# A change to a kernel

A Trainium2 kernel in raw Bass. Each change is traced through the code before it is run; then its result is given, and at the end why.

## The inputs

From the reference program:

~~~python
kernel_name = 'mk_gnn_preln_d1_gnn_r8_884bc8'
~~~

The reference program's inputs, by name, type and shape:

~~~text
x: float32 [12500, 128]
src: int32 [400000]
dst: int32 [400000]
edge_attr_32: float32 [400000, 32]
edge_weight1: float32 [400000, 1]
node_vec1: float32 [12500, 1]
L0_gnn_w_src: float32 [128, 128]
L0_gnn_b_src: float32 [128]
L0_gnn_w_dst: float32 [128, 128]
L0_gnn_fc_w1: float32 [32, 64]
L0_gnn_fc_b1: float32 [64]
L0_gnn_fc_w2: float32 [64, 64]
L0_gnn_fc_b2: float32 [64]
L0_gnn_fc_w3: float32 [64, 128]
L0_gnn_fc_b3: float32 [128]
L0_gnn_w_sep: float32 [128, 256]
L0_gnn_b_sep: float32 [256]
L0_gnn_alpha_dot: float32 [1, 8, 16]
L0_gnn_w_proj: float32 [128, 128]
L0_gnn_b_proj: float32 [128]
~~~

## The kernel

This version passes the check below. Parts that the changes do not touch are left out, as marked.

~~~python
import concourse.bass as bass
from concourse import mybir
from contextlib import ExitStack
P = 128
N, E, C = 12500, 400000, 128
RAD, FC = 32, 64
H, AH = 8, 16
NB = -(-N // P)
CE = 2 * P
REL_W = CE // 2
ROW_W = REL_W + CE
TE = 2 * CE
SUB = TE // P
NT = -(-E // CE)
G = 16
LAG = 30
NI = -(-(NT + NB - 1) // (2 * G)) * 2 * G
NTILE = NI // 2
NG = NTILE // G
TPAD = NI - NB + 1
EPAD = TPAD * CE
NK = NI // P
STEP = 2 ** (G - 1)
RW = 4
RSRC, RDST, REA = 0, 1, 2
HV = AH + 1
AW = H * HV
EC = E // P
BIG = 1e30
PARTS = 2
FAR = -1e6
SS = 5
NS = E // (SS * P)
NQ = -(-EPAD // TE)
def need(eng, sem, count):
    if isinstance(count, int) and count <= 0:
        return
    eng.wait_ge(sem, count)
def drive(eng, body, total, unroll):
    last = total // unroll - 1
    for j in range(unroll):
        body(0, j)
    with eng.Fori(1, last) as g:
        for j in range(unroll):
            body(g, j)
    for i in range(last * unroll, total):
        body(i // unroll, i % unroll)
def stream(eng, step, last=NG + 2):
    for g in range(last):
        for j in range(G):
            step(g, j)
def gnn_kernel(nc, x, src, dst, edge_attr, edge_weight, w_src, b_src, w_dst, fc_w1, fc_b1, fc_w2, fc_b2,
               fc_w3, fc_b3, w_sep, b_sep, alpha_dot, w_proj, b_proj, attr_t, out):
    f32, i32, bf16, f32r = mybir.dt.float32, mybir.dt.int32, mybir.dt.bfloat16, mybir.dt.float32r
    ALU = mybir.AluOpType
    ACT = mybir.ActivationFunctionType
    ctx = ExitStack()
    def sb(name, shape, dt=f32):
        return ctx.enter_context(nc.sbuf_tensor(name, shape, dt))
    def dram(name, shape, dt=f32):
        return nc.dram_tensor(name, shape, dt, kind="Internal").ap()
    def column(v):
        return v.rearrange("(p a) -> p a", a=1)
    def spread(v, n):
        return bass.AP(tensor=v.tensor, offset=v.offset, ap=[[0, n], [1, v.shape[0]]])
    def flat(v):
        return v.rearrange("t e -> (t e)")
# ... lines 68 to 83 left out
    with ctx:
# ... lines 85 to 110 left out
        z_ps = ctx.enter_context(nc.psum_tensor("z_ps", [P, 2, 512], f32))
        xT_ps = ctx.enter_context(nc.psum_tensor("xT_ps", [P, 512], f32))
        a_ps = ctx.enter_context(nc.psum_tensor("a_ps", [P, 512], f32))
        v_ps = ctx.enter_context(nc.psum_tensor("v_ps", [P, 512], f32))
        sc_ps = ctx.enter_context(nc.psum_tensor("sc_ps", [P, 512], f32))
        rad_ps = ctx.enter_context(nc.psum_tensor("rad_ps", [P, 2, 512], f32))
        PS = [z_ps[:, 0]] + [v[:, :] for v in (xT_ps, a_ps, v_ps, sc_ps)] + [z_ps[:, 1], rad_ps[:, 0], rad_ps[:, 1]]
        node_stage = ctx.enter_context(ExitStack())
        xs = node_stage.enter_context(nc.sbuf_tensor("xs", [P, NB, C], f32))
        wnode = node_stage.enter_context(nc.sbuf_tensor("wnode", [P, 2 * C], f32))
        bsrc = node_stage.enter_context(nc.sbuf_tensor("bsrc", [P, C], f32))
        XA, XZ = 32, 64
        s_x = [node_stage.enter_context(nc.semaphore(f"x_in{n}")) for n in range(3)]
        s_w = node_stage.enter_context(nc.semaphore("node_weights_in"))
        dst_next = node_stage.enter_context(nc.sbuf_tensor("dst_next", [P, EC + 1], f32))
        far = node_stage.enter_context(nc.sbuf_tensor("far", [1, EPAD - E], f32))
        zeros = node_stage.enter_context(nc.sbuf_tensor("zeros", [1, EPAD - E], f32))
        firsts = node_stage.enter_context(nc.sbuf_tensor("firsts", [1, NT - 1], f32))
        s_est = node_stage.enter_context(nc.semaphore("edges_stored"))
        tail = N - (NB - 1) * P
        with ExitStack() as part, nc.Block() as block:
            def tb(name, shape, dt=f32):
                return part.enter_context(nc.sbuf_tensor(name, shape, dt))
            def ts(name):
                return part.enter_context(nc.semaphore(name))
# ... lines 136 to 193 left out
            def _(act):
                act.dma_start(wnode[:, 0:C], w_src).then_inc(s_w, 16)
                act.dma_start(wnode[:, C:2 * C], w_dst).then_inc(s_w, 16)
                act.dma_start(bsrc[:, :], spread(b_src, P)).then_inc(s_w, 16)
                act.wait_ge(s_v, 1)
                act.dma_start(xs[0:tail, NB - 1, :], x[(NB - 1) * P:N, :]).then_inc(s_x[2], 16)
                act.wait_ge(s_ein, 16)
                act.dma_start(xs[:, 0:XA, :], x[0:XA * P, :].rearrange("(b p) c -> p b c", p=P)).then_inc(s_x[0], 16)
            @block.tensor
            def _(pe):
                pe.wait_ge(s_v, 4)
                pe.matmul(count_ps[0:1, 0:1], lhsT=steps_down[:, :], rhs=ones[:, :], start=True, stop=True).then_inc(s_p, 1)
        with ExitStack() as part, nc.Block() as block:
            def tb(name, shape, dt=f32):
                return part.enter_context(nc.sbuf_tensor(name, shape, dt))
            def ts(name):
                return part.enter_context(nc.semaphore(name))
# ... lines 211 to 236 left out
            def one_field(v):
                return v[0:E].rearrange("(t s p) -> t p s", s=SS, p=P)
            def subtiles(v):
                return v[0:E].rearrange("(t s p) f -> t p s f", s=SS, p=P)
# ... lines 241 to 274 left out
            def _(pool):
                flag = pool.value_load(unsorted[0:1, 0:1], min_val=0, max_val=1)
                with pool.If(flag == 1):
# ... lines 278 to 281 left out
                    for n, moving, n_digit, n_ops, free, loaded, vec, prod, (scat, go) in loops:
                        if not moving:
                            continue
                        with pool.Fori(0, NS) as t:
                            for s in range(SS):
# ... lines 287 to 289 left out
                                if n == 0:
                                    pool.indirect_dma_start(records_by_low[0:E], at, keys[:, s], None).then_inc(scat[0], 16)
                                    pool.indirect_dma_start(attrs_by_low[0:E], at, moved[:, s], None).then_inc(scat[1], 16)
                                else:
                                    for m, (f, to) in enumerate(kept):
                                        pool.indirect_dma_start(to[0:E].rearrange("(e a) -> e a", a=1), at,
                                                                keys[:, s, f:f + 1], None).then_inc(scat[m], 16)
                                    pool.indirect_dma_start(attrs[0:E], at, moved[:, s], None).then_inc(scat[3], 16)
                            for scattered in scat:
                                pool.wait_ge(scattered, 16 * SS * (t + 1))
# ... lines 300 to 326 left out
                                def done(ins, k):
                                    ins.then_inc(vec, 1)
                                    dve.wait_ge(vec, (t * SS + s) * n_ops + k)
# ... lines 330 to 368 left out
        with ExitStack() as part, nc.Block() as block:
            def tb(name, shape, dt=f32):
                return part.enter_context(nc.sbuf_tensor(name, shape, dt))
            def ts(name):
                return part.enter_context(nc.semaphore(name))
            S = 7
# ... lines 375 to 435 left out
            RS, CI = 10, 7
# ... lines 437 to 440 left out
            def prepass_at(b, d):
                return (b - d) // S if b >= d and (b - d) % S == 0 and (b - d) // S < NK else None
            n_loads = 4 + 8 + 1 + 2 * H + 4
            @block.sync
            def _(sp):
# ... lines 446 to 462 left out
                def store_nodes(b):
                    sp.wait_ge(s_src, b + 1)
                    sp.dma_start(msg_src[P * b:P * (b + 1), :], src_out[:, b % S]).then_inc(s_nst[b % S], 16)
                    sp.wait_ge(s_p1, b + 1)
                    sp.dma_start(msg_dst[b], dst_parts[:, b % S].rearrange("p n c -> p (n c)").bitcast(f32)).then_inc(s_nst[b % S], 16)
                def store_rows(k):
                    u = k % 2
                    rows = slice(P * k, P * (k + 1))
                    sp.wait_ge(s_eg[u], 16 * (k // 2 + 1))
                    sp.dma_start(edge_rows[rows, REL_W:ROW_W], ea_g[:, u]).then_inc(s_out[u], 16)
                    sp.wait_ge(s_row, RS * (k + 1))
                    sp.dma_start(pen_rows[rows, :], pen[:, u]).then_inc(s_out[u], 16)
                    sp.dma_start(mask_rows[rows, :], mask[:, u]).then_inc(s_out[u], 16)
                    sp.dma_start(edge_rows[rows, 0:REL_W], rel_b[:, u].bitcast(f32)).then_inc(s_out[u], 16)
                    sp.wait_ge(s_idxd, 2 * k + 1)
                    sp.dma_start(idx_rows[8 * k:8 * (k + 1)].rearrange("g p c -> p g c"),
                                 idx_t[:, u].rearrange("p (g c) -> p g c", g=8)).then_inc(s_out[u], 16)
                for b in range(NB):
# ... lines 481 to 487 left out
                    if b == NB - 2:
                        sp.wait_ge(s_line, 16)
                        sp.wait_ge(s_word, 3)
                        sp.dma_start(lines[:, :, 0:NI], per_item.unsqueeze(0)).then_inc(s_line, 16)
                sp.dma_start(pen_rows[NI:NI + 1, :], pen[0:1, 0]).then_inc(s_out[0], 16)
                sp.wait_ge(s_pens, 4)
# ... lines 494 to 500 left out
            def _(pool):
# ... lines 502 to 505 left out
                def gather_rows(k):
# ... lines 507 to 513 left out
                    at = bass.IndirectOffsetOnAxis(ap=chunk_c[:, k:k + 1], axis=0)
                    pool.indirect_dma_start(drow[:, u, 1:CE + 1], None, dst_s, at).then_inc(s_dg[u], 16)
                    pool.indirect_dma_start(drow[:, u, 0:1], None, flat(dst_s).rearrange("(e a) -> e a", a=1),
                                            bass.IndirectOffsetOnAxis(ap=prev_c[:, k:k + 1], axis=0)).then_inc(s_dg[u], 16)
                    pool.indirect_dma_start(src_g[:, u], None, src_s, at).then_inc(s_sg[u], 16)
                    pool.indirect_dma_start(ea_g[:, u], None, ea_s, at).then_inc(s_eg[u], 16)
                for k in range(NK):
                    gather_rows(k)
# ... lines 522 to 531 left out
                def moments(a, z):
                    for b in range(a, z):
                        dve.bn_stats(stats[:, b, :], xs[:, b, :]).then_inc(s_bn, 1)
# ... lines 535 to 616 left out
                def src_rows(b):
                    dve.wait_ge(s_mm, b + 1)
                    need(dve, s_nst[b % S], 32 * (b // S))
                    dve.tensor_tensor(src_out[:, b % S], PS[2 + b % 2][:, 0:C], bsrc[:, :], ALU.add).then_inc(s_src, 1)
                def second_part(b):
                    dve.wait_ge(s_p0, b + 1)
                    dve.tensor_tensor(dst_parts[:, b % S, 1], PS[4 + b % 2][:, 0:C], dst_parts[:, b % S, 0], ALU.subtract).then_inc(s_p1, 1)
# ... lines 624 to 652 left out
                def indices(k):
                    u = k % 2
                    dve.wait_ge(s_turn, k + 1)
                    need(dve, s_out[u], 80 * (k // 2))
                    dve.tensor_copy(idx_t[:, u].rearrange("p (i r) -> p i r", r=2),
                                    turned_ps[u][:, 0:CE].rearrange("p (r i) -> p i r", r=2)).then_inc(s_idxd, 1)
                    dve.tensor_copy(rel_tab[:, CE * k:CE * (k + 1)].rearrange("p (i r) -> p i r", r=2),
                                    turned_ps[u][:, CE:2 * CE].rearrange("p (r i) -> p i r", r=2)).then_inc(s_idxd, 1)
# ... lines 661 to 679 left out
                def by_group(v):
                    return v.rearrange("o (g n) -> o g n", n=G)
# ... lines 682 to 695 left out
                def norm(b):
                    need(act, s_hT, b - 1)
                    act.activation(h[:, b % 2, :], xs[:, b, :], ACT.Relu, bias=shift[:, b:b + 1], scale=rstd[:, b:b + 1]).then_inc(s_h, 1)
                def copy_hT(b):
                    act.wait_ge(s_hT, b + 1)
                    need(act, s_mm, b - 1)
                    act.activation(hT[:, b % 2, :], PS[b % 2][:, 0:C], ACT.Copy).then_inc(s_hTs, 1)
                def first_part(b):
                    act.wait_ge(s_mm, b + 1)
                    need(act, s_nst[b % S], 32 * (b // S))
                    act.activation(dst_parts[:, b % S, 0], PS[4 + b % 2][:, 0:C], ACT.Copy).then_inc(s_p0, 1)
# ... lines 707 to 737 left out
                def transpose(b):
                    pe.wait_ge(s_h, b + 1)
                    need(pe, s_hTs, b - 1)
                    pe.transpose(PS[b % 2][:, 0:C], h[:, b % 2, :], ident[:, :]).then_inc(s_hT, 1)
                def product(b):
                    pe.wait_ge(s_hTs, b + 1)
                    if b == 0:
                        pe.wait_ge(s_ci, 1)
                        pe.wait_ge(s_word, 1)
                    need(pe, s_p1, b - 1)
                    pe.matmul(PS[4 + b % 2][:, 0:C], lhsT=hT[:, b % 2, :], rhs=wnode[:, C:2 * C], start=True, stop=True)
                    pe.matmul(PS[2 + b % 2][:, 0:C], lhsT=hT[:, b % 2, :], rhs=wnode[:, 0:C], start=True, stop=True).then_inc(s_mm, 1)
                def turn(k):
                    u = k % 2
                    need(pe, s_idxd, 2 * (k - 1))
                    pe.wait_ge(s_row, RS * k + 4)
                    for r in range(2):
                        pe.transpose(turned_ps[u][:, r * P:(r + 1) * P], src_f[:, u, r * P:(r + 1) * P], ident[:, :])
                    for r in range(2):
                        last = pe.transpose(turned_ps[u][:, CE + r * P:CE + (r + 1) * P], rel[:, u, r * P:(r + 1) * P], ident[:, :])
                    last.then_inc(s_turn, 1)
# ... lines 759 to 779 left out
        with ExitStack() as part, nc.Block() as block:
            def tb(name, shape, dt=f32):
                return part.enter_context(nc.sbuf_tensor(name, shape, dt))
            def ts(name):
                return part.enter_context(nc.semaphore(name))
            U, R, V = 4, 4, 32
            KS = 21
            AHEAD = U - 1
            UA = 8
            AHEAD_A = UA - 1
            NPAIR = NTILE // 2
# ... lines 791 to 836 left out
            s_soft = ts("softmax_steps")
            s_x1, s_x2, s_exp, s_wp, s_wT = ts("ends_by_head"), ts("carries_by_row"), ts("exp_done"), ts("weights_turned"), ts("weights_by_edge")
            s_fp = ts("factor_product")
            s_apart = ts("places_apart")
            def there(t):
                return not isinstance(t, int) or 0 <= t < NTILE
            def group(n):
                return not isinstance(n, int) or 0 <= n < NG
            def later(g, j, d):
                return g + (j + d) // G, (j + d) % G
            def edges(v):
                return v.rearrange("(t i) e -> t (i e)", i=2)
# ... lines 849 to 852 left out
            def _(sp):
                at = {}
                to_come = {}
                def steer_to(g, j):
                    half = j % (G // 2)
                    if half == 0:
                        at["word"] = sp.value_load(steer[0:1, bass.ds(2 * g + j // (G // 2), 1)], min_val=0, max_val=NB * STEP - 1)
                        at["block"] = at["word"] // STEP
                        for m in range(1, 2 * half):
                            at["block"] = at["block"] + (at["word"] // 2 ** (m - 1)) % 2
                    out = []
                    for i in range(2):
                        m = 2 * half + i
                        if m:
                            at["block"] = at["block"] + (at["word"] // 2 ** (m - 1)) % 2
                        at["block"] = nc.s_assert_within(sp.snap(at["block"]), 0, NB - 1, skip_runtime_bounds_check_because="there are NB blocks")
                        chunk = nc.s_assert_within(2 * (G * g + j) + i - at["block"], 0, TPAD - 1,
                                                   skip_runtime_bounds_check_because="the numbers of an item's chunk and block add up to its own")
                        out.append((chunk, at["block"]))
                    return out
                def load_attr(g, j, attr_v):
                    t = G * g + j
                    u = t % UA
                    items = steer_to(g, j)
                    if t >= UA and t % 2 == 0:
                        need(sp, s_z1, (t - UA) // 2 + 1)
                    rows = slice(2 * RAD * (j % 2), 2 * RAD * (j % 2 + 1))
                    for i, (c, b) in enumerate(items):
                        sp.dma_start(attr[rows, 2 * (u // 2) + i], attr_v[bass.ds(c, 1)].rearrange("o f e -> (o f) e")).then_inc(s_attr[u // 2], 16)
                    to_come[t] = [b for c, b in items]
                def load(g, j):
                    t = G * g + j
                    u = j % U
                    k = t // 2
                    need(sp, s_D, t - U + 1)
                    for i, b in enumerate(to_come.pop(t)):
                        sp.dma_start(win[:, u, i].rearrange("p n c -> p (n c)").bitcast(f32),
                                     msg_dst[bass.ds(b, 1)].rearrange("o p c -> p (o c)")).then_inc(s_rows[k % 2], 16)
                    if t % 2 == 0:
                        need(sp, s_rads, k - 1)
                        sp.dma_start(rows_bc[:, k % 2].rearrange("p i w -> p (i w)"),
                                     edge_rows.rearrange("(k i) w -> k (i w)", i=4)[bass.ds(k, 1), :].broadcast_to((P, 4 * ROW_W))).then_inc(s_rows[k % 2], 16)
                def load_masks(n):
                    need(sp, s_soft, KS * n - 1)
                    for a in range(4):
                        rows = slice(32 * a, 32 * (a + 1))
                        sp.dma_start(mask[rows, :],
                                     mask_by_row[bass.ds(n, 1), a].rearrange("o q e -> (o q) e").unsqueeze(1).broadcast_to((4, H, TE))).then_inc(s_pm, 16)
                        sp.dma_start(pen[rows, 0:TE + 1],
                                     pen_by_row[bass.ds(n, 1), a].rearrange("o q e -> (o q) e").unsqueeze(1).broadcast_to((4, H, TE + 1))).then_inc(s_pm, 16)
                    sp.dma_start(row_pen[:, :], row_pens[bass.ds(n, 1), :].broadcast_to((H, 2 * G))).then_inc(s_pm, 16)
                    sp.dma_start(rel_first[:, :], per_item[2:3, :].rearrange("o (n i) -> (o n) i", i=2 * G)[bass.ds(n, 1), 0:1].broadcast_to((H, 1)),
                                 allow_slow_non_contiguous=True).then_inc(s_pm, 16)
                def store(g, j):
                    k = (G * g + j) // 2
                    sp.wait_ge(s_run, 4 * k + 4)
                    sp.dma_start(sums[bass.ds(4 * k, 4)].rearrange("i p c -> p i c"),
                                 run[:, 2 * (k % 2):2 * (k % 2) + 2].rearrange("p n i c -> p (n i) c")).then_inc(s_rst[k % 2], 16)
                def stepper(attr_v):
                    def step(g, j):
                        t = G * g + j
                        if there(t + AHEAD_A):
                            load_attr(*later(g, j, AHEAD_A), attr_v)
                        if there(t + AHEAD):
                            load(*later(g, j, AHEAD))
                        if there(t) and j == 1:
                            if not (isinstance(g, int) and g == 0):
                                sp.wait_ge(s_gath[U - 1], 64 * U * g)
                                sp.dma_start(idx[:, 1], idx_rows[bass.ds(2 * g + 1, 1)].rearrange("o p c -> p (o c)")).then_inc(s_idx[1], 16)
                        if there(t) and j == 9 and group(g + 1):
                            sp.wait_ge(s_gath[U - 1], 64 * U * g + 128)
                            sp.dma_start(idx[:, 0], idx_rows[bass.ds(2 * g + 2, 1)].rearrange("o p c -> p (o c)")).then_inc(s_idx[0], 16)
                        if group(g) and j == 14:
                            load_masks(g)
                        if j % 2 == 0 and there(t - LAG - 1):
                            store(*later(g, j, -LAG - 1))
                    for half in range(2):
                        sp.dma_start(idx[:, half], idx_rows[half]).then_inc(s_idx[half], 16)
# ... lines 931 to 943 left out
            def _(pool):
                def gather(g, j):
                    t = G * g + j
                    u = j % U
                    if j % 8 == 0:
                        pool.wait_ge(s_idx[j // 8], 16 * g + 16)
                    need(pool, s_xT, t - U + 1)
                    pool.sem_inc(s_go, 1)
                    for s in range(SUB):
                        at = SUB * (j % 8) + s
                        pool.indirect_dma_start(gath[:, u, s], None, msg_src,
                                                bass.IndirectOffsetOnAxis(ap=idx[:, j // 8, at:at + 1], axis=0)).then_inc(s_gath[u], 16)
                stream(pool, gather, NG)
            @block.vector
            def _(dve):
                def soft(n, j):
# ... lines 960 to 986 left out
                    elif j == 8:
# ... lines 988 to 990 left out
                        dve.tensor_tensor(carried[:, :, :], rad_ps[:, 1, X2:X2 + 2 * G].rearrange("p (w n) -> p w n", n=G),
                                          sel[:, :].unsqueeze(1).broadcast_to((P, 2, G)), ALU.mult).then_inc(s_soft, 1)
                        dve.wait_ge(s_soft, k + 12)
                        dve.tensor_reduce(carry_in[:, :], carried[:, :, :], mybir.AxisListType.X, ALU.add).then_inc(s_soft, 1)
# ... lines 995 to 1011 left out
                        dve.wait_ge(s_fp, n + 1)
                        dve.tensor_scalar(factor[:, :], rad_ps[:, 1, XF:XF + H], 1.0, None, ALU.add).then_inc(s_soft, 1)
                def scale_rad(g, j):
                    t = G * g + j
                    k = t // 2
                    dve.wait_ge(s_rad, k + 1)
                    dve.scalar_tensor_tensor(rads[:, j % 4:j % 4 + 2].rearrange("p n (i e) -> p (n i) e", i=2),
                                             rad_ps[:, :, :].rearrange("p n (i e) -> p (n i) e", i=2), b3[:, :],
                                             rows_bc[:, k % 2, :, REL_W:ROW_W], ALU.add, ALU.mult).then_inc(s_rads, 1)
                def mark(g, j):
                    a = G * g + j
                    u = j % 4
                    if a + LAG - 2 >= NTILE:
                        need(dve, s_agg, a - 2)
                    dve.tensor_tensor(hot[:, u:u + 2].rearrange("p n s q -> p (n s) q"), iota_row[:, :].unsqueeze(1).broadcast_to((P, 2 * SUB, P)),
                                      rel_tab[:, bass.ds(SUB * a, 2 * SUB)].unsqueeze(2).broadcast_to((P, 2 * SUB, P)), ALU.is_equal).then_inc(s_hot, 1)
                def weigh(g, j):
                    a = G * g + j
                    u = j % 4
                    if a + LAG - 1 >= NTILE:
                        need(dve, s_agg, a - 2)
                        if j == 0:
                            dve.wait_ge(s_wT, g + 1)
                    slot = G * (g % 2) + j
                    for n in range(2):
                        at = 32 * ((j + n) % 4) + H * (j // 4)
                        last = dve.tensor_tensor(wval[:, u + n], vals[:, slot + n],
                                                 wT[:, :, at:at + H].unsqueeze(3).broadcast_to((P, SUB, H, HV)), ALU.mult)
                    last.then_inc(s_wv, 1)
                def accumulate(g, j):
                    a = G * g + j
                    r = j % R
                    dve.wait_ge(s_agg, a + 1)
                    if j % 2:
                        need(dve, s_run, 2 * a)
                    before = run[:, (j - 1) % R, 1]
                    if j == 0:
                        dve.wait_ge(s_soft, KS * g + KS)
                        dve.tensor_tensor(rescaled[:, :].rearrange("p (h k) -> p h k", h=H), before.rearrange("p (h k) -> p h k", h=H),
                                          factor[:, :].unsqueeze(2).broadcast_to((P, H, HV)), ALU.mult).then_inc(s_clear, 1)
                        dve.wait_ge(s_clear, g + 2)
                        before = rescaled[:, :]
                    if j % 2 == 0:
                        need(dve, s_rst[r // 2], 16 * (4 * g + j // R))
                    dve.scalar_tensor_tensor(run[:, r, 0], before, keep[:, bass.ds(2 * a, 1)], rad_ps[:, j % 2, 0:AW],
                                             ALU.mult, ALU.add).then_inc(s_run, 1)
                    dve.wait_ge(s_run, 2 * a + 1)
                    dve.scalar_tensor_tensor(run[:, r, 1], run[:, r, 0], keep[:, bass.ds(2 * a + 1, 1)], rad_ps[:, j % 2, AW:2 * AW],
                                             ALU.mult, ALU.add).then_inc(s_run, 1)
                def step(g, j):
                    t = G * g + j
                    if there(t):
                        dve.wait_ge(s_xT, t + 1)
                        if j % 2 == 0:
                            dve.wait_ge(s_rads, t // 2 + 1)
                        dve.tensor_tensor(msgT[:, j % 2], xT_ps[:, :], rads[:, j % 4], ALU.mult).then_inc(s_msg, 1)
                    if group(g - 1) and j == 14:
                        soft(g - 1, j)
                    if j % 2 == 0:
                        if there(t + 2 - LAG):
                            mark(*later(g, j, 2 - LAG))
                        if there(t - LAG):
                            accumulate(*later(g, j, -LAG))
                        if group(g - 1) and j != 14:
                            soft(g - 1, j)
                    else:
                        if there(t - LAG):
                            accumulate(*later(g, j, -LAG))
                        if there(t + 1 - LAG):
                            weigh(*later(g, j, 1 - LAG))
                        if there(t + 1):
                            scale_rad(*later(g, j, 1))
                    if there(t):
                        dve.wait_ge(s_sil, t + 1)
                        dve.scalar_tensor_tensor(sil[:, j % 8], a_ps[:, :], 0.25, sil[:, j % 8], ALU.mult, ALU.add).then_inc(s_al, 1)
                    if j % 2 and group(g - 1):
                        soft(g - 1, j)
                dve.memset(vals[:, :, :, :, AH], 1.0)
                dve.memset(run[:, R - 1, 1], 0.0)
                dve.memset(carry[:, :], -BIG).then_inc(s_clear, 1)
                dve.wait_ge(s_clear, 1)
                scale_rad(0, 0)
                stream(dve, step)
            @block.scalar
            def _(act):
                def first(k):
                    act.wait_ge(s_z1, k + 1)
                    act.activation(h1[:, :, :, :].rearrange("p i r e -> p r i e"), z_ps[:, 0, :].rearrange("p (r i e) -> p r i e", r=2, i=2),
                                   ACT.Silu, bias=b1[:, :]).then_inc(s_h1, 1)
                def second(k):
                    act.wait_ge(s_z2, k + 1)
                    act.activation(h2[:, :], z_ps[:, 1, :], ACT.Silu, bias=b2[:, :]).then_inc(s_h2, 1)
                def measure(g, j):
                    k = (G * g + j) // 2
                    act.wait_ge(s_rows[k % 2], 80 * (k // 2) + 80)
                    act.activation(apart[:, :, :], rows_bc[:, k % 2, :, 0:REL_W].bitcast(bf16), ACT.Square, bias=row_below[:, :]).then_inc(s_apart, 1)
                def prepare_hotT(g, j):
                    act.wait_ge(s_apart, (G * g + j) // 2 + 2)
                    act.activation(hotT[:, j % 4:j % 4 + 2].rearrange("p n (i e) -> p (n i) e", i=2), apart[:, :, :], ACT.Relu, bias=1.0, scale=-1.0).then_inc(s_hotT, 1)
                def copy_values(g, j):
                    t = G * g + j
                    act.wait_ge(s_v, t + 1)
                    act.activation(vals[:, G * (g % 2) + j, :, :, 0:AH], v_ps[:, :].rearrange("p (s h k) -> p s h k", s=SUB, h=H), ACT.Copy).then_inc(s_vout, 1)
                def step(g, j):
                    t = G * g + j
                    if there(t - 1):
                        copy_values(*later(g, j, -1))
                    if j % 2 and there(t + 1):
                        second((t + 1) // 2)
                        prepare_hotT(*later(g, j, 1))
                    if group(g - 1) and j == 12:
                        n = g - 1
                        act.wait_ge(s_wp, n + 1)
                        act.activation(wT[:, :, :].rearrange("p s n -> p (s n)"), v_ps[:, :], ACT.Copy).then_inc(s_wT, 1)
                    if there(t):
                        act.wait_ge(s_a, t + 1)
                        act.activation(sil[:, j % 8], a_ps[:, :], ACT.Silu, bias=ba[:, :]).then_inc(s_sil, 1)
                    if j % 2 and there(t + 3):
                        first((t + 3) // 2)
                    if group(g - 1) and j == 11:
                        n = g - 1
                        act.wait_ge(s_soft, KS * n + 17)
                        act.activation(shifted[:, :], shifted[:, :], ACT.Exp)
                        act.activation(drop[:, :], drop[:, :], ACT.Exp).then_inc(s_exp, 1)
                    if j % 2 == 0 and there(t + 2):
                        measure(*later(g, j, 2))
                act.activation(row_below[:, :], row_number[:, :], ACT.Copy, scale=-1.0).then_inc(s_apart, 1)
                act.wait_ge(s_apart, 1)
                measure(0, 0)
                prepare_hotT(0, 0)
                first(0)
                second(0)
                first(1)
                stream(act, step)
            @block.tensor
            def _(pe):
                def z1(k, r):
                    u = k % (UA // 2)
                    if r == 0:
                        pe.wait_ge(s_attr[u], 64 * (k // (UA // 2)) + 64)
                        need(pe, s_h1, k)
                    product = pe.matmul(z_ps[:, 0, CE * r:CE * (r + 1)], lhsT=w1[:, r], rhs=attr[:, 2 * u:2 * u + 2].rearrange("p i e -> p (i e)"),
                                        start=True, stop=True)
                    if r:
                        product.then_inc(s_z1, 1)
                def z2(k):
                    pe.matmul(z_ps[:, 1, :], lhsT=w2[:, :], rhs=h1[:, :, :, :].rearrange("p i r e -> p (i r e)"), start=True, stop=True).then_inc(s_z2, 1)
                def radial(k):
                    pe.wait_ge(s_h2, k + 1)
                    for n in range(2):
                        rows = slice(FC * n, FC * (n + 1))
                        last = pe.matmul(rad_ps[:, n, :], lhsT=w3[rows, :], rhs=h2[rows, :], start=True, stop=True, tile_position=(FC * n, 0))
                    last.then_inc(s_rad, 1)
                def dst_part(g, j):
                    t = G * g + j
                    if j % 2 == 0:
                        pe.wait_ge(s_hotT, t // 2 + 1)
                    for i in range(2):
                        cols = slice(CE * i, CE * (i + 1))
                        for n in range(PARTS):
                            last = pe.matmul(xT_ps[:, cols], lhsT=win[:, j % U, i, n], rhs=hotT[:, j % 4, cols],
                                             start=(i == 0 and n == 0), stop=False, skip_group_check=True)
                    last.then_inc(s_D, 1)
                def aggregate(g, j):
                    a = G * g + j
                    if j % 2 == 0:
                        pe.wait_ge(s_wv, a // 2 + 1)
                    for i in range(2):
                        for r in range(2):
                            s = 2 * i + r
                            last = pe.matmul(rad_ps[:, j % 2, AW * i:AW * (i + 1)], lhsT=hot[:, j % 4, s], rhs=wval[:, j % 4, s].rearrange("p h k -> p (h k)"),
                                             start=(r == 0), stop=(r == 1))
                    last.then_inc(s_agg, 1)
                def scores(g, w):
                    pe.wait_ge(s_al, G * g + 4 * w + 4)
                    if w == 0:
                        need(pe, s_soft, KS * (g - 1) + 1)
                    for a in range(4):
                        last = pe.matmul(sc_ps[32 * a:32 * a + 32, :], lhsT=adot[:, w], rhs=sil[:, (4 * w + a) % 8], start=(w == 0), stop=(w == 3),
                                         tile_position=(0, 32 * a), skip_group_check=True)
                    last.then_inc(s_sc, 1)
                def soft(n, j):
                    if j == 6:
                        pe.wait_ge(s_soft, KS * n + 5)
                        pe.matmul(rad_ps[0:H, 1, X1:X1 + 2 * G], lhsT=head_of[:, :], rhs=ends[:, :], start=True, stop=True).then_inc(s_x1, 1)
                    elif j == 8:
                        pe.wait_ge(s_soft, KS * n + 9)
                        pe.matmul(rad_ps[:, 1, X2:X2 + G], lhsT=head_of_t[:, :], rhs=carry[:, 0:G], start=True, stop=True)
                        pe.matmul(rad_ps[:, 1, X2 + G:X2 + 2 * G], lhsT=head_of_t[:, :], rhs=carry[:, 19:19 + G], start=True, stop=True).then_inc(s_x2, 1)
                    elif j == 12:
                        pe.wait_ge(s_exp, n + 1)
                        need(pe, s_vout, min(G * (n + 1) + j, NTILE))
                        for s in range(SUB):
                            last = pe.transpose(v_ps[:, s * P:(s + 1) * P], shifted[:, s * P:(s + 1) * P], ident[:, :])
                        last.then_inc(s_wp, 1)
# ... lines 1207 to 1209 left out
                def small_read(n, j):
                    if j in (7, 9, 15):
                        pe.wait_ge(s_soft, KS * n + {7: 7, 9: 12, 15: KS}[j])
                def step(g, j):
                    t = G * g + j
                    q = j % 2
                    if there(t):
                        pe.wait_ge(s_gath[j % U], 64 * (4 * g + j // U) + 64)
                        for s in range(SUB):
                            last = pe.matmul(xT_ps[:, s * P:(s + 1) * P], lhsT=gath[:, j % U, s], rhs=ident[:, :], is_transpose=True,
                                             start=False, stop=True, skip_group_check=True)
                        last.then_inc(s_xT, 1)
                        if there(t // 2 * 2 + 4):
                            z1(t // 2 + 2, q)
                        if q == 0:
                            pe.wait_ge(s_rads, t // 2 + 1)
                    if group(g - 1):
                        small_read(g - 1, j)
                    if there(t - LAG):
                        aggregate(*later(g, j, -LAG))
                    if group(g - 1) and j in (6, 8, 14):
                        soft(g - 1, j)
                    if j % 4 == 0 and there(t - 1):
                        scores(g if j else g - 1, j // 4 - 1 if j else 3)
                    if group(g - 1) and j == 12:
                        soft(g - 1, j)
                    if there(t):
                        pe.wait_ge(s_msg, t + 1)
                        pe.matmul(a_ps[:, :], lhsT=wa[:, :], rhs=msgT[:, q], start=True, stop=True).then_inc(s_a, 1)
                        if q and there(t + 1):
                            need(pe, s_run, 2 * (t - LAG) + 2)
                            radial((t + 1) // 2)
                        need(pe, s_vout, t)
                        if group(g - 1) and j == 12:
                            pe.wait_ge(s_wT, g)
                        for s in range(SUB):
                            last = pe.matmul(v_ps[:, s * P:(s + 1) * P], lhsT=msgT[:, q, s * P:(s + 1) * P], rhs=wv[:, :], start=True, stop=True)
                        last.then_inc(s_v, 1)
                        if q == 0 and there(t + 2):
                            z2(t // 2 + 1)
                        if there(t + 1):
                            dst_part(*later(g, j, 1))
                for r in range(2):
                    z1(0, r)
# ... lines 1254 to 1259 left out
        with ExitStack() as part, nc.Block() as block:
            def tb(name, shape, dt=f32):
                return part.enter_context(nc.sbuf_tensor(name, shape, dt))
            def ts(name):
                return part.enter_context(nc.semaphore(name))
            S, NP, CH = 7, NB // 2, 14
            tail = N - (NB - 1) * P
            rows_x = tb("rows_x", [P, NB, C])
            agg = tb("agg", [P, S, 2, H, HV])
            den, share = tb("den", [P, S, 2, H]), tb("share", [P, S, 2])
            mean, meanT = tb("mean", [P, S, 2, C]), tb("meanT", [P, S, 2, C])
# ... lines 1271 to 1276 left out
            def load_x(eng, c):
                if c < NB // CH - 1:
                    eng.dma_start(rows_x[:, CH * c:CH * (c + 1)], x[P * CH * c:P * CH * (c + 1), :].rearrange("(b p) c -> p b c", p=P)).then_inc(s_x[c % 3], 16)
                else:
                    eng.dma_start(rows_x[:, CH * c:NB - 1], x[P * CH * c:P * (NB - 1), :].rearrange("(b p) c -> p b c", p=P)).then_inc(s_x[c % 3], 16)
                    eng.dma_start(rows_x[0:tail, NB - 1], x[P * (NB - 1):N, :]).then_inc(s_x[c % 3], 16)
            def load_sums(eng, q, i):
                u = q % S
                last = eng.value_load(last_item[0:1, 2 * q + i:2 * q + i + 1], min_val=0, max_val=NI - 1)
                need(eng, s_mean, 2 * (q - S + 1))
                eng.dma_start(agg[:, u, i].rearrange("p h k -> p (h k)"), sums[bass.ds(last, 1)].rearrange("o p c -> p (o c)")).then_inc(s_in[u], 16)
            @block.sync
            def _(sp):
                def store(c):
                    sp.wait_ge(s_fin, CH // 2 * (c + 1))
                    if c < NB // CH - 1:
                        sp.dma_start(out[P * CH * c:P * CH * (c + 1), :].rearrange("(b p) c -> p b c", p=P), rows_x[:, CH * c:CH * (c + 1)]).then_inc(s_out, 16)
                    else:
                        sp.dma_start(out[P * CH * c:P * (NB - 1), :].rearrange("(b p) c -> p b c", p=P), rows_x[:, CH * c:NB - 1]).then_inc(s_out, 16)
                        sp.dma_start(out[P * (NB - 1):N, :], rows_x[0:tail, NB - 1]).then_inc(s_out, 16)
                for q in range(NP):
                    load_sums(sp, q, 0)
                    if q == 1:
                        load_x(sp, 0)
                    if q % S == S - 2 and q > S:
                        store(q // S - 1)
                store(NB // CH - 1)
                sp.wait_ge(s_out, 16 * (NB // CH + 1))
            @block.gpsimd
            def _(pool):
                pool.wait_ge(s_bw, 5)
                for q in range(NP):
                    pair = rows_x[:, 2 * q:2 * q + 2]
                    pool.wait_ge(s_mean, 2 * q + 2)
                    pool.tensor_tensor(shared[:, q % 2], bias_out[:, :].unsqueeze(1).broadcast_to((P, 2, C)),
                                       share[:, q % S].unsqueeze(2).broadcast_to((P, 2, C)), ALU.mult).then_inc(s_bias, 1)
                    pool.wait_ge(s_bias, 2 * q + 1)
                    pool.wait_ge(s_xb, q // (CH // 2) + 1)
                    pool.tensor_tensor(pair, pair, shared[:, q % 2], ALU.add).then_inc(s_bias, 1)
            @block.vector
            def _(dve):
# ... lines 1318 to 1321 left out
                def den_at(q):
                    return 2 * q if q > 1 else q + 1
                def inverse_at(q):
                    return 2 * q + 3 if q < NP - 1 else 2 * NP
                def guard_den(q):
                    dve.wait_ge(s_in[q % S], 32 * (q // S + 1))
                    dve.tensor_scalar(den[:, q % S], agg[:, q % S, :, :, AH], 1e-16, None, ALU.add).then_inc(s_inv, 1)
                def invert(q):
                    dve.wait_ge(s_inv, den_at(q))
                    dve.reciprocal(den[:, q % S], den[:, q % S]).then_inc(s_inv, 1)
                def divide(q):
                    u = q % S
                    dve.wait_ge(s_inv, inverse_at(q))
                    need(dve, s_T, q - S + 1)
                    dve.tensor_tensor(mean[:, u].rearrange("p i (h k) -> p (i h) k", h=H), agg[:, u, :, :, 0:AH].rearrange("p i h k -> p (i h) k"),
                                      den[:, u].rearrange("p i h -> p (i h)").unsqueeze(2).broadcast_to((P, 2 * H, AH)), ALU.mult).then_inc(s_mean, 1)
                    need(dve, s_bias, 2 * (q - S) + 1)
                    dve.tensor_tensor(share[:, u], agg[:, u, :, 0, AH], den[:, u, :, 0], ALU.mult).then_inc(s_mean, 1)
                def finish(q):
                    pair = rows_x[:, 2 * q:2 * q + 2].rearrange("p b c -> p (b c)")
                    dve.wait_ge(s_mm, q + 1)
                    dve.wait_ge(s_bias, 2 * q + 2)
                    dve.tensor_tensor(pair, PS[2 + q % 2][:, 0:2 * C], pair, ALU.add).then_inc(s_fin, 1)
# ... lines 1345 to 1347 left out
                for q in range(NP):
# ... lines 1349 to 1353 left out
                    if q % (CH // 2) == 0:
                        c = q // (CH // 2)
                        chunk = rows_x[:, CH * c:CH * (c + 1)]
                        dve.wait_ge(s_x[c % 3], 16 * (c // 3 + 1) if c < NB // CH - 1 else 16 * (c // 3 + 2))
                        dve.tensor_tensor(chunk, chunk, bproj[:, :].unsqueeze(1).broadcast_to((P, CH, C)), ALU.add).then_inc(s_xb, 1)
                    if q > 1:
                        finish(q - 2)
# ... lines 1361 to 1384 left out
                def turn(q):
                    pe.wait_ge(s_mean, 2 * q + 1)
                    need(pe, s_Ts, q if q > 1 else 0)
                    for i in range(2):
                        last = pe.transpose(PS[q % 2][:, i * P:(i + 1) * P], mean[:, q % S, i], ident[:, :])
                    last.then_inc(s_T, 1)
                def project(q):
                    pe.wait_ge(s_Ts, q + 2)
                    need(pe, s_fin, q - 1)
                    for i in range(2):
                        last = pe.matmul(PS[2 + q % 2][:, i * C:(i + 1) * C], lhsT=meanT[:, q % S, i], rhs=wproj[:, :], start=True, stop=True)
                    last.then_inc(s_mm, 1)
# ... lines 1397 to 1401 left out
_INS = ["x", "src", "dst", "edge_attr_32", "edge_weight1", "L0_gnn_w_src", "L0_gnn_b_src", "L0_gnn_w_dst",
        "L0_gnn_fc_w1", "L0_gnn_fc_b1", "L0_gnn_fc_w2", "L0_gnn_fc_b2", "L0_gnn_fc_w3", "L0_gnn_fc_b3",
        "L0_gnn_w_sep", "L0_gnn_b_sep", "L0_gnn_alpha_dot", "L0_gnn_w_proj", "L0_gnn_b_proj"]
def kernel(**inputs):
# ... lines 1406 to 1411 left out
    for name in _INS:
# ... lines 1413 to 1416 left out
        args.append(nc.dram_tensor(f"in_{name}", a.shape, _mybir.dt.from_np(a.dtype), kind="ExternalInput").ap())
# ... lines 1418 to 1421 left out
    args.append(nc.dram_tensor("in_edge_attr_t", a.shape, _mybir.dt.from_np(a.dtype), kind="ExternalInput").ap())
    out = nc.dram_tensor("out", (N, C), _mybir.dt.float32, kind="ExternalOutput").ap()
# ... lines 1424 to 1427 left out
~~~

## The check

Each version is built for the chip and then run in the instruction-level simulator with its race detector on. The run must end, and the outputs must be finite and agree with the reference within bounds. A version can fail by a data race, a semaphore race, a deadlock, NaN or inf, wrong values, a read of memory that it has not written, or a refusal by the build. The simulator fills memory that was never written with NaN and refuses most reads of bytes that still belong to an earlier tile. The race detector takes semaphore waits and drains, with what follows from them, as order. Queue order serves between TensorE's matmuls and transposes, except in the row-tile case below; on another engine it does not order a compute instruction's write after an earlier compute instruction's read, whatever the distance. It also counts as data races, when nothing orders them, two engines on one PSUM bank and 32-partition quadrant, reads included; two matmuls from different row tiles of one tiling mode into one bank and quadrant; and two Pool instructions in which different Q7 cores both read or both write the same 16 partitions, the cores being counted from each operand's start partition. A wait on an engine's compute instruction covers its earlier compute instructions. Most reads of SBUF or PSUM bytes last written under another tensor's name are refused, padding included.

## Change 1, to the kernel above

~~~diff
--- before.py
+++ after.py
@@ -1033,11 +1033,8 @@
                         if j == 0:
                             dve.wait_ge(s_wT, g + 1)
                     slot = G * (g % 2) + j
-                    for n in range(2):
-                        at = 32 * ((j + n) % 4) + H * (j // 4)
-                        last = dve.tensor_tensor(wval[:, u + n], vals[:, slot + n],
-                                                 wT[:, :, at:at + H].unsqueeze(3).broadcast_to((P, SUB, H, HV)), ALU.mult)
-                    last.then_inc(s_wv, 1)
+                    at = 32 * (j % 4) + H * (j // 4)
+                    dve.tensor_tensor(wval[:, u], vals[:, slot], wT[:, :, at:at + H].unsqueeze(3).broadcast_to((P, SUB, H, HV)), ALU.mult).then_inc(s_wv, 1)
                 def accumulate(g, j):
                     a = G * g + j
                     r = j % R
@@ -1077,10 +1074,10 @@
                     else:
                         if there(t - LAG):
                             accumulate(*later(g, j, -LAG))
-                        if there(t + 1 - LAG):
-                            weigh(*later(g, j, 1 - LAG))
                         if there(t + 1):
                             scale_rad(*later(g, j, 1))
+                    if there(t + 1 - LAG):
+                        weigh(*later(g, j, 1 - LAG))
                     if there(t):
                         dve.wait_ge(s_sil, t + 1)
                         dve.scalar_tensor_tensor(sil[:, j % 8], a_ps[:, :], 0.25, sil[:, j % 8], ALU.mult, ALU.add).then_inc(s_al, 1)
@@ -1174,8 +1171,7 @@
                     last.then_inc(s_D, 1)
                 def aggregate(g, j):
                     a = G * g + j
-                    if j % 2 == 0:
-                        pe.wait_ge(s_wv, a // 2 + 1)
+                    pe.wait_ge(s_wv, a + 1)
                     for i in range(2):
                         for r in range(2):
                             s = 2 * i + r
~~~

### Trace

**Step 1. The diff, hunk by hunk.**
- Hunk 1 (`weigh`): the two-tile loop becomes one `dve.tensor_tensor` per tile. It touches `wval[:, u]`, `vals[:, slot]`, `wT` columns `at:at+H`, and `s_wv`, now +1 per tile.
- Hunk 2 (DVE `step`): `weigh(*later(g, j, 1 - LAG))` leaves the odd branch, runs on every step, and on odd steps now follows `scale_rad`.
- Hunk 3 (`aggregate`): the PE waits `s_wv >= a + 1` for every tile. Before, it waited `a // 2 + 1` on even tiles.

**Step 2. Constants and trips.** NT = 1563 and NB = 98, so NI = 1664, NTILE = 832 and NG = 52; LAG = 30. At step t, `weigh` handles a = t − 29. The old code ran it at t = 29, 31, ..., covering tiles (0,1), (2,3), and so on. The new code runs it at t = 29, 30, ..., 860 with a = 0 to 831. The stream has 54·16 = 864 steps, so t = 860 is reached. The final `s_wv` is 832, and the last aggregate, a = 831 at t = 861, waits for 832. The counts agree.

**Step 3. Does the new wait close a cycle?** The PE runs `aggregate(a)` at step a + 30 and needs the DVE's weigh(a) from its step a + 29. On odd t the DVE now runs `scale_rad` first, which waits `s_rad`. That comes from `radial((t+1)//2)` at PE step t, after `aggregate(t − 30)`, which needs weigh(t − 30) from DVE step t − 1. `radial` also needs `s_run >= 2*(t-LAG)+2`, raised by `accumulate(t − 30)` before `scale_rad`. For t = 31: weigh(1) at DVE step 30, aggregate(1) at PE step 31, accumulate(1), radial, scale_rad, weigh(2). There is no cycle. Past t = 831 `scale_rad` is absent, and the chain only gets shorter.

**Step 4. `wval` reuse.** weigh(a) writes slot a % 4, last read by aggregate(a − 4), so `s_agg >= a - 3` is needed. In the same DVE step, `accumulate(t − 30)` has already waited `s_agg >= t - 29 = a`, which is stronger. In the tail `need(dve, s_agg, a - 2)` holds as well. For the read after the write, aggregate(a) waits `s_wv >= a + 1`, the increment of exactly that tile. Closed.

**Step 5. `hot` as seen by the PE.** `mark` writes tiles a and a + 1 at even step a + 28. weigh(a) is issued at a + 29 and weigh(a + 1) at a + 30. Both follow the mark on the DVE, and a wait on an engine's compute instruction covers its earlier compute instructions, so `s_wv` still covers `hot`. Mark's reuse at t overwrites tiles t − 32 and t − 31. The previous step's accumulate waited `s_agg >= t - 30`, which covers aggregates through t − 31. Closed.

**Step 6. `vals` reuse.** Slot a % 32 is rewritten by `copy_values` for tile a + 32, which waits `s_v >= a + 33`. That value product follows the PE's aggregate(a + 2), which waits `s_wv >= a + 3`. The weigh(a) read is therefore complete. Fresh data is about 28 tiles old, and the DVE's earlier `s_sil` waits follow the relevant Act copy. Closed.

**Step 7. `wT` read after write.** Group n's `wT` is written by Act in step (n + 1, j = 12), before that step's `s_sil` increment. weigh of tile 16n runs at t = 16n + 29, which is (n + 1, j = 13). The DVE waited `s_sil >= t + 1` at j = 12. In the tail, `dve.wait_ge(s_wT, g + 1)` does the same. The first read is ordered.

**Step 8. `wT` overwrite after the last read.** `wT` has one copy, and Act rewrites all of it with `act.activation(wT[:, :, :]..., v_ps[:, :], ACT.Copy)`. Group n's last tile, a = 16n + 15, used to be weighed at t = 16n + 43, which is (n + 2, j = 11). It is now weighed at t = 16n + 44, which is (n + 2, j = 12). Act's rewrite for group n + 1 also belongs to step (n + 2, j = 12). Does some wait put the rewrite after this read?

First instance: n = 0, t = 44, g = 2, j = 12. weigh(15) has at = 32·3 + 8 = 104 and reads columns 104:112 of every partition and subtile.

**Step 9. The chain in front of Act's write at t = 44.**
- Act waits `s_wp >= 2`, raised by the PE's `soft(1, 12)`.
- Before that, the PE runs aggregate(14), which waits `s_wv >= 15`. That covers weigh(0) through weigh(14), not weigh(15).
- `scores(2, 2)` waits `s_al >= 32 + 8 + 4 = 44`. That is the increment of DVE step 43, issued before weigh(15). The step-44 increment would make it 45.
- `soft` itself waits `s_exp >= 2` and `s_vout >= min(44, 832) = 44`. The latter is tile 43's copy, which Act makes at the start of step 44 from the PE's step-43 product, itself needing only `s_msg >= 44`.
- `s_exp` hangs on `s_soft >= KS*1 + 17`. Act waits for it in step 43, before it can raise `s_sil` for step 44. The DVE waits for that `s_sil` immediately after weigh(15). The needed soft step must therefore be issued before that wait, and every `soft` call up to there also precedes weigh(15). The body of `soft` is partly left out, but its place in `step` settles this.

**Step 10. Could the DVE side give the order instead?** weigh(15) sits after `accumulate(14)`, which waits `s_agg >= 15`. The PE raises that just before `scores` and `soft`, so from there both sides run freely: the DVE through accumulate(14), `soft(1, 12)` and weigh(15), the PE through scores, four transposes and then Act's copy. The first wait that includes weigh(15) is the PE's `s_wv >= 16` at step 45, or `s_msg >= 46` there, both after the `wT` copy. Nor does weigh(15) wait on anything that would make its read precede the copy. The read and the write are unordered, on different engines, in the same SBUF bytes. If the copy lands first, tile 15 gets group 1's weights.

**Step 11. Was it ordered before?** The old weigh(14, 15) stood at DVE step 43, ahead of the `s_al` increment to 44 that `scores(2, 2)` waits for, and aggregate(14) waited `s_wv >= 8`, the increment of that very pair. Both waits are in front of the transposes. The change moves the odd tile out from behind both.

**Step 12. Operands.** Each `weigh` instruction keeps the shape of one old loop trip, SBUF to SBUF, so no new legality or PSUM question arises.

**Step 13. Weighing.** Counts, `wval`, `hot`, `vals` and the wait graph hold. The `wT` fault recurs at every group boundary from t = 44 on and needs no special timing to be unordered. Wrong values may also follow on some schedules, but the race detector should meet the unordered pair first. The forecast is a data race between the DVE's read of `wT` in weigh of tile 15 and Act's rewrite of `wT`.

Verdict before the run: it fails with a data race (chance of passing: 4 in 100).

### Result

The version failed with a data race.

~~~text
RaceCondition: Single-core race (core 0)
READ(wT) without proper synchronization with prior op WRITE(wT) which is Activation instruction #491, but this READ is only synchronized with Activation instructions through #489.
Prior Instruction I-103737 : ACT Activation wait:S[weights_turned]>=2 out=[dt.float32@wT_set:[[512, 128], [1, 512]]] in=[dt.float32@v_ps_set:[[512, 128], [1, 512]], 0, 1, 0] func=ActivationFunctionType.Copy  update:S[weights_by_edge]++1
Current Instruction I-91525 : DVE TensorTensor out=[dt.float32@wval_set+1632:[[2176, 128], [1, 544]]] in=[dt.float32@vals_set+8160:[[17408, 128], [1, 544]], dt.float32@wT_set+120:[[512, 128], [128, 4], [1, 8], [0, 17]]] op=AluOpType.mult  update:S[weighted]++1
~~~

## Trying a fix

Step 10 found it. Column 120 is `at` for j = 15, and `wval` +1632 and `vals` +8160 are slots 3 and 15: tile 15. The write waiting `weights_turned` >= 2 is group 1's. Act's copy needs `s_wv` >= G * n before it.

~~~diff
--- before.py
+++ after.py
@@ -1120,4 +1120,5 @@
                         n = g - 1
                         act.wait_ge(s_wp, n + 1)
+                        need(act, s_wv, G * n)
                         act.activation(wT[:, :, :].rearrange("p s n -> p (s n)"), v_ps[:, :], ACT.Copy).then_inc(s_wT, 1)
                     if there(t):
~~~

For n = 1 the copy now waits for 16 increments, the last from weigh(15); the largest count, 816, stays below 832. The DVE issues weigh(15) before waiting for step 44's `s_sil`, and its printed earlier waits need only older Act work. Later increments follow the counted ones on the DVE. The risk is a deadlock if the left-out part of `soft` waits for this copy, which seems unlikely. A pass is likely. Chance of passing: 88 in 100.

The patched version passed the check.

The pass confirms that `need(act, s_wv, G * n)` orders the old group's last read before the copy and closes no cycle. The hidden waits of `soft`, about which the forecast guessed, did no harm; the patched version was not run on a chip. It cures the fault and keeps every part of the change. It gives up the overlap of `weigh(15)` with Act's copy; the same wait on the PE before the transposes looks possible, untested.

## Why change 1 failed

The rule comes from the check's description: on different engines, semaphore waits or drains, or what follows from them, must order a read before the rewrite of the same bytes. `wT` has one copy. Before the change, the pair's place at DVE step 43 put the read ahead of both waits named in step 11, which lead to the copy. A chip could be harmed: the Trainium skill's architecture page calls the engines independent processors and unsynced concurrent access to the same memory a real hazard, and tile 15 could take group 1's weights.

The trace in hindsight. The forecast was right, for the real cause. Steps 8 to 10 decided it, and the pass of the patched version, whose one new line is the missing wait, bears them out.

Step 8 is false in "at = 32·3 + 8 = 104 and reads columns 104:112". For j = 15, `H * (j // 4)` is 24, so `at` is 120 and the columns are 120:128. The conclusion stands, since Act rewrites all of `wT`.

Step 6 is false for tile 831 in "the DVE's earlier `s_sil` waits follow the relevant Act copy". Act makes that copy in step 832, after its last `s_sil` increment. The wait `s_wT >= 52` in front of weigh(816) covers it instead, so the conclusion stands.

Step 9 is false in "itself needing only `s_msg >= 44`". The PE also waits `s_vout >= 43` and, for `radial`, `s_run >= 28` before that product. Neither includes weigh(15).

Step 9 argued around the partly left-out `soft` by its call place only. The result settles that its hidden waits do not order this pair. The order in which the copy came first, left open in step 10, is the one reported.

To carry over. When paired work is split so that one half runs a step later, check every buffer it reads, those with a single copy first. Find the next rewrite of the same bytes, and confirm that a semaphore wait or a drain, or queue order where the check counts it, puts the moved read before that rewrite.
